# A change to a kernel

A Trainium2 kernel in Tile for eight cores. Each change is traced through the code before it is run; then its result is given, and at the end why.

## The inputs

From the reference program:

~~~python
kernel_name = 'mk_prb_d1_jaxref_r4_e2b38f'
~~~

The reference program's inputs, by name, type and shape, before any split over the cores:

~~~text
L0_attn_hidden_states: bfloat16 [2, 4096, 512]
L0_attn_Wq: bfloat16 [512, 512]
L0_attn_Wk: bfloat16 [512, 512]
L0_attn_Wv: bfloat16 [512, 512]
L0_attn_Wb: bfloat16 [512, 16]
L0_attn_o_norm_weight: bfloat16 [32]
L0_attn_Wo: bfloat16 [512, 512]
L0_ffn_gate_w: bfloat16 [512, 1536]
L0_ffn_up_w: bfloat16 [512, 1536]
L0_ffn_down_w: bfloat16 [1536, 512]
L0_ffn_gate_scale: bfloat16 [1536]
L0_ffn_up_scale: bfloat16 [1536]
L0_ffn_down_scale: bfloat16 [512]
~~~

## The kernel

This version passes the check below. Lines that stand in the diff are not repeated here, as marked.

~~~python
from concourse import mybir
# ... lines 2 to 7 stand in the diff
I16 = mybir.dt.int16
ALU = mybir.AluOpType
ACTF = mybir.ActivationFunctionType
AX = mybir.AxisListType
MESH = ("core_a", "core_b", "hbm")
GROUPS = [list(range(8))]
# ... lines 14 to 22 stand in the diff
    shape = list(a.shape)
    shape[axis] = n
    return a.to_broadcast(shape)
def rsqrt(nc, pool, x, n, tag):
    v = nc.vector
    y = pool.tile([128, n], F32, name=f"{tag}_y")
    t = pool.tile([128, n], F32, name=f"{tag}_t")
    v.tensor_single_scalar(out=t[:].bitcast(I32), in_=x[:].bitcast(I32), scalar=1, op=ALU.logical_shift_right)
    v.tensor_scalar(out=y[:].bitcast(I32), in0=t[:].bitcast(I32), scalar1=-1.0, scalar2=float(0x5F3759DF), op0=ALU.mult, op1=ALU.add)
    for _ in range(3):
        v.tensor_tensor(out=t[:], in0=y[:], in1=y[:], op=ALU.mult)
        v.tensor_tensor(out=t[:], in0=t[:], in1=x[:], op=ALU.mult)
        v.tensor_scalar(out=t[:], in0=t[:], scalar1=-0.5, scalar2=1.5, op0=ALU.mult, op1=ALU.add)
        v.tensor_tensor(out=y[:], in0=y[:], in1=t[:], op=ALU.mult)
    return y
def kernel(tc, ins, outs):
    nc = tc.nc
    out = outs[0]
# ... lines 41 to 66 stand in the diff
        mlow = const.tile([128, 32], BF, name="mlow")
        mupp = const.tile([128, 32], BF, name="mupp")
# ... lines 69 to 84 stand in the diff
        nc.vector.memset(ind32[:], 0.0)
# ... lines 86 to 150 stand in the diff
            for t in range(4):
                st = sm.tile([128, 6], F32, name="st")
                nc.vector.bn_stats(out=st[:], in_=xs[b * 4 + t][:])
                nc.vector.bn_aggr(out=mv[:, t, :], in_=st[:])
            ve = sm.tile([128, 4], F32, name="ve")
# ... lines 156 to 194 stand in the diff
                    PE.matmul(pz[:, t, :], xnT[:, k, b * 4 + t, :], wb[:, k, :], start=k == 0, stop=k == 3)
            th = sm.tile([128, 64], F32, name="th")
            nc.scalar.activation(th[:], pz[:].rearrange("p t h -> p (t h)"), ACTF.Tanh, scale=0.5)
            sx = sm.tile([128, 128], F32, name="sx")
            nc.vector.tensor_scalar(out=sx[:, 64:128], in0=th[:], scalar1=0.5, scalar2=0.5, op0=ALU.mult, op1=ALU.add)
            kraw = []
            for t in range(4):
# ... lines 202 to 211 stand in the diff
            rs = rsqrt(nc, sm, sx, 128, "kb")
            sqb = sm.tile([128, 64], F32, name="sqb")
            ksc = sm.tile([128, 64], F32, name="ksc")
            nc.vector.tensor_tensor(out=sqb[:], in0=sx[:, 64:128], in1=rs[:, 64:128], op=ALU.mult)
            nc.vector.tensor_tensor(out=ksc[:], in0=sqb[:], in1=rs[:, 0:64], op=ALU.mult)
# ... lines 217 to 228 stand in the diff
                                        in1=QIv[:, c, :, :, 1, :].rearrange("p t g i -> p (t g) i"), op=ALU.mult)
            pqs = ppb.tile([128, 16, 4], F32, name="pqs", tag="pb")
            for tg in range(16):
                PE.matmul(pqs[:, tg, :], qs[:, tg].rearrange("p c i -> p (c i)"), ind[:], start=True, stop=True)
# ... lines 233 to 308 stand in the diff
            for t in range(4):
                for hh in range(2):
                    pz_ = pps.tile([128, 8, 64], F32, name="pzg", tag="ps")
                    for h8 in range(8):
# ... lines 313 to 347 stand in the diff
                for g in range(4):
# ... lines 349 to 360 stand in the diff
                pq = pps.tile([128, 4, 4, 32], F32, name="pqe", tag="ps")
                for t in range(4):
# ... lines 363 to 369 stand in the diff
        az = allz[:].rearrange("p (r b g s) -> p r b g s", r=8, b=2, g=4)
        sall_ = t4("sall")
        sall = sall_[:].rearrange("p (r b g i) -> p r b g i", r=8, b=2, g=4)
        nc.gpsimd.memset(sall[:, 0], 0.0)
        nc.vector.tensor_copy(sall[:, 1], az[:, 0, :, :, 32:64])
        for j in range(1, 7):
            pj = pps.tile([128, 2, 4, 32], F32, name="pj", tag="ps")
            for b in range(2):
                for g in range(4):
                    for hq in range(4):
                        PE.matmul(pj[Q[hq], b, g, :], az[Q[hq], j, b, g, 0:32], sall[Q[hq], j, b, g, :], start=True, stop=True)
            nc.vector.tensor_tensor(out=sall[:, j + 1], in0=pj[:], in1=az[:, j, :, :, 32:64], op=ALU.add)
        ssel = const.tile([128, 2, 4, 32], BF, name="ssel")
# ... lines 383 to 391 stand in the diff
            OTv = OT[:].rearrange("p (t g c i) -> p t g c i", t=4, g=4, c=4)
            QEv = S["QE"][:].rearrange("p (c t g i) -> p c t g i", c=4, t=4, g=4)
            osq = work.tile([128, 16, 4, 32], BF, name="qs", bufs=1)
            for c in range(4):
                po = pps.tile([128, 4, 4, 32], F32, name="pot", tag="ps")
                for hq in range(4):
                    PE.matmul(po[Q[hq]].rearrange("p t g i -> p (t g i)"), i32t[Q[hq], :], S["O2"][Q[hq], c * 512:c * 512 + 512], start=True, stop=False)
                for t in range(4):
                    for g in range(4):
                        for hq in range(4):
                            PE.matmul(po[Q[hq], t, g, :], ZE[Q[hq], t * 4 + c, g, 32:64], QIv[Q[hq], c, t, g, 1, :], start=False, stop=False)
                for g in range(4):
# ... lines 404 to 411 stand in the diff
            r2 = sm.tile([128, 64], F32, name="r2")
            nc.vector.tensor_tensor(out=r2[:], in0=pos[:].rearrange("p a q -> p (a q)"), in1=S["qe"][:], op=ALU.add)
            rr = rsqrt(nc, sm, r2, 64, "ro")
            rb = work.tile([128, 64, 32], BF, name="rb", tag="qs", bufs=1)
            nc.vector.tensor_copy(rb[:], bc(rr[:], 2, 32))
            for g in range(4):
                pb = ppb.tile([128, 4, 128], F32, name="pbr", tag="pb")
                for t in range(4):
                    PE.matmul(pb[:, t, :], rb[:, (t * 4 + g) * 4:(t * 4 + g) * 4 + 4, :].rearrange("p a i -> p (a i)"), ident[:], start=True, stop=True)
# ... lines 421 to 437 stand in the diff
~~~

## The check

Each version is built for the chip and then run in the instruction-level simulator with its race detector on. The run must end, and the outputs must be finite and agree with the reference within bounds. A version can fail by a data race, a semaphore race, a deadlock, NaN or inf, wrong values, a read of memory that it has not written, or a refusal by the build. The simulator fills memory that was never written with NaN and refuses most reads of bytes that still belong to an earlier tile. Tile gives a tile its slot at its first write; tiles of one tag take their slots in the order in which the code first writes them, while other ready work may be reordered; a deadlock over slots is found when the kernel is built.

## Change 1, to the kernel above

~~~diff
--- before.py
+++ after.py
@@ -2,6 +2,8 @@
 import concourse.bass as bass
 from concourse.masks import make_identity
 from concourse.kernels.custom_comms.mesh import tile_mesh_allgather_device
+from concourse.kernels.custom_comms.operand import get_peer_info
+from concourse.libnrt import PhysicalAddress, logical_to_physical_core_id
 BF = mybir.dt.bfloat16
 F32 = mybir.dt.float32
 I32 = mybir.dt.int32
@@ -14,9 +16,10 @@
 def input_shard_spec():
     return {
         "L0_attn_hidden_states": (None, MESH, None),
-        "L0_ffn_gate_w": (MESH, None),
-        "L0_ffn_up_w": (MESH, None),
-        "L0_ffn_down_w": (MESH, None),
+        "L0_ffn_gate_w": (None, MESH),
+        "L0_ffn_up_w": (None, MESH),
+        "L0_ffn_down_w": (None, MESH),
+        "L0_ffn_down_scale": (MESH,),
     }
 def bc(ap, axis, n):
     a = ap.unsqueeze(axis)
@@ -41,26 +44,54 @@
     pid = nc.vector.partition_id()
     x_in = ins["L0_attn_hidden_states"]
     PE = nc.tensor
+    E = mybir.EngineType
     Q = [slice(32 * q, 32 * q + 32) for q in range(4)]
-    gs_d = nc.dram_tensor("ffn_gs", [98304], BF)
-    us_d = nc.dram_tensor("ffn_us", [98304], BF)
-    ds_d = nc.dram_tensor("ffn_ds", [98304], BF)
-    gf_d = nc.dram_tensor("ffn_gf", [8 * 98304], BF)
-    uf_d = nc.dram_tensor("ffn_uf", [8 * 98304], BF)
-    df_d = nc.dram_tensor("ffn_df", [8 * 98304], BF)
-    mine_d = nc.dram_tensor("out_mine", [1024, 512], BF)
-    every_d = nc.dram_tensor("out_every", [8 * 1024, 512], BF)
+    PAIRS = ((0, 1), (2, 3))
+    land = [nc.dram_tensor(f"land{t}", [8, 128, 512], BF) for t in range(8)]
     const = tc.sbuf_pool(name="const", bufs=1)
     sm = tc.sbuf_pool(name="small", bufs=2)
     work = tc.sbuf_pool(name="work", bufs=3)
     big = tc.sbuf_pool(name="bigp", bufs=1)
-    ppb = tc.psum_pool(name="ppb", bufs=4)
+    ppb = tc.psum_pool(name="ppb", bufs=2)
+    ppf = tc.psum_pool(name="ppf", bufs=1)
     pps = tc.psum_pool(name="pps", bufs=4)
-    with const as const, sm as sm, work as work, big as big, ppb as ppb, pps as pps:
+    with const as const, sm as sm, work as work, big as big, ppb as ppb, ppf as ppf, pps as pps:
         def t4(name):
-            return big.tile([128, 2048], BF, name=name, tag="t4", bufs=11)
+            return big.tile([128, 2048], BF, name=name, tag="t4", bufs=12)
         def t8(name):
-            return big.tile([128, 4096], BF, name=name, tag="t8", bufs=5)
+            return big.tile([128, 4096], BF, name=name, tag="t8", bufs=6)
+        def ps2(name, shape):
+            return [pps.tile(shape, F32, name=name, tag="ps") for _ in range(2)]
+        def evac(i, out, in_):
+            if i % 4 == 1:
+                nc.vector.tensor_copy(out, in_)
+            else:
+                nc.scalar.copy(out, in_)
+        xs = []
+        for t in range(8):
+            xt = const.tile([128, 512], BF, name=f"x{t}")
+            nc.sync.dma_start(out=xt[:], in_=x_in[t // 4, (t % 4) * 128:(t % 4) * 128 + 128, :])
+            xs.append(xt)
+        W = {}
+        for nm in ("k", "v", "q"):
+            W[nm] = t4("w" + nm)
+            nc.scalar.dma_start(out=W[nm][:].rearrange("p (k n) -> p k n", k=4),
+                                in_=ins["L0_attn_W" + nm].rearrange("(k p) n -> p k n", p=128))
+            if nm == "k":
+                wb = const.tile([128, 4, 16], BF, name="wb")
+                nc.scalar.dma_start(out=wb[:], in_=ins["L0_attn_Wb"].rearrange("(k p) n -> p k n", p=128))
+        gsh = t4("gsh")
+        ush = t4("ush")
+        dsh = t4("dsh")
+        dsc = sm.tile([128, 64], BF, name="dsc", bufs=1)
+        with nc.allow_non_contiguous_dma(reason="column shards"):
+            nc.gpsimd.dma_start(out=gsh[:, 0:768].rearrange("p (k n) -> p k n", k=4),
+                                in_=ins["L0_ffn_gate_w"].rearrange("(k p) n -> p k n", p=128))
+            nc.gpsimd.dma_start(out=ush[:, 0:768].rearrange("p (k n) -> p k n", k=4),
+                                in_=ins["L0_ffn_up_w"].rearrange("(k p) n -> p k n", p=128))
+            nc.gpsimd.dma_start(out=dsh[:, 0:768].rearrange("p (k n) -> p k n", k=12),
+                                in_=ins["L0_ffn_down_w"].rearrange("(k p) n -> p k n", p=128))
+            nc.gpsimd.dma_start(out=dsc[:], in_=ins["L0_ffn_down_scale"][:].partition_broadcast(128))
         ident = const.tile([128, 128], BF, name="ident")
         make_identity(nc, ident[:])
         i32t = const.tile([128, 32], BF, name="i32t")
@@ -69,16 +100,11 @@
         minc = const.tile([128, 32], BF, name="minc")
         for q in range(4):
             nc.vector.tensor_copy(i32t[Q[q], :], ident[Q[q], Q[q]])
-        for t, op, val in ((mlow, ALU.is_gt, -1.0), (mupp, ALU.is_lt, -1.0), (minc, ALU.is_le, 1.0)):
+        for t, val, cmp, step, mult in ((mlow, -1.0, ALU.is_gt, -1, 1), (mupp, -1.0, ALU.is_gt, 1, -1), (minc, 1.0, ALU.is_ge, 1, -1)):
             nc.gpsimd.memset(t[:], val)
             for q in range(4):
-                cmp, base, pat, mult = {
-                    ALU.is_gt: (ALU.is_gt, 0, [[-1, 32]], 1),
-                    ALU.is_lt: (ALU.is_gt, 0, [[1, 32]], -1),
-                    ALU.is_le: (ALU.is_ge, 0, [[1, 32]], -1),
-                }[op]
-                nc.gpsimd.affine_select(out=t[Q[q], :], in_=t[Q[q], :], compare_op=cmp, fill=0.0, base=base,
-                                        pattern=pat, channel_multiplier=mult)
+                nc.gpsimd.affine_select(out=t[Q[q], :], in_=t[Q[q], :], compare_op=cmp, fill=0.0, base=0,
+                                        pattern=[[step, 32]], channel_multiplier=mult)
         ind = const.tile([128, 4], BF, name="ind")
         ind32 = const.tile([128, 4], BF, name="ind32")
         nc.vector.memset(ind[:], 0.0)
@@ -86,65 +112,6 @@
         for q in range(4):
             nc.vector.memset(ind[Q[q], q:q + 1], 1.0)
             nc.vector.memset(ind32[Q[q], q:q + 1], 1.0 / 32)
-        xs = []
-        for t in range(8):
-            xt = work.tile([128, 512], BF, name="xt", bufs=4)
-            nc.sync.dma_start(out=xt[:], in_=x_in[t // 4, (t % 4) * 128:(t % 4) * 128 + 128, :])
-            xs.append(xt)
-        W = {}
-        for nm in ("q", "k", "v"):
-            W[nm] = t4("w" + nm)
-            nc.scalar.dma_start(out=W[nm][:].rearrange("p (k n) -> p k n", k=4),
-                                in_=ins["L0_attn_W" + nm].rearrange("(k p) n -> p k n", p=128))
-        wb = const.tile([128, 4, 16], BF, name="wb")
-        nc.scalar.dma_start(out=wb[:], in_=ins["L0_attn_Wb"].rearrange("(k p) n -> p k n", p=128))
-        gud = t4("gud")
-        dsh_ = t4("dsh")
-        gsh, ush = gud[:, 0:768], gud[:, 768:1536]
-        dsh = dsh_[0:96, 0:1024]
-        dsc = work.tile([96, 512], BF, name="dsc", tag="w1", bufs=10)
-        nc.gpsimd.dma_start(out=gsh, in_=ins["L0_ffn_gate_w"][:, :].flatten().rearrange("(p f) -> p f", p=128))
-        nc.gpsimd.dma_start(out=ush, in_=ins["L0_ffn_up_w"][:, :].flatten().rearrange("(p f) -> p f", p=128))
-        nc.gpsimd.dma_start(out=dsh, in_=ins["L0_ffn_down_w"][:, :].rearrange("(p r) n -> p (r n)", r=2))
-        nc.gpsimd.dma_start(out=dsc[:], in_=ins["L0_ffn_down_scale"][:].partition_broadcast(96))
-        for src, P, N, dst in ((gsh, 128, 768, gs_d), (ush, 128, 768, us_d), (dsh, 96, 1024, ds_d)):
-            e = dsh_[0:P, 1024:1024 + N] if P == 128 else gud[0:P, 0:N]
-            m_, s_ = t4("qm"), t4("qs")
-            m = m_[:].bitcast(F32)[:P, :N]
-            s = s_[:].bitcast(F32)[:P, :N]
-            nc.vector.tensor_single_scalar(out=e.bitcast(I16), in_=src.bitcast(I16), scalar=0x7F80, op=ALU.bitwise_and)
-            nc.vector.tensor_scalar(out=m, in0=e, scalar1=2.0 ** -6, scalar2=1.5 * 2.0 ** 20, op0=ALU.max, op1=ALU.mult)
-            nc.gpsimd.tensor_tensor(out=s, in0=m, in1=src, op=ALU.add)
-            nc.gpsimd.tensor_tensor(out=src, in0=s, in1=m, op=ALU.subtract)
-            if P == 96:
-                dv = src.rearrange("p (r n) -> p r n", r=2)
-                nc.gpsimd.tensor_tensor(out=dv, in0=dv, in1=bc(dsc[:], 1, 2), op=ALU.mult)
-            nc.gpsimd.dma_start(out=dst[:].rearrange("(p f) -> p f", p=P), in_=src)
-        for a, b in ((gf_d, gs_d), (uf_d, us_d), (df_d, ds_d)):
-            tile_mesh_allgather_device(tc, a[:], b[:], replica_groups=GROUPS)
-        wg = const.tile([128, 4, 1536], BF, name="wg")
-        wu = const.tile([128, 4, 1536], BF, name="wu")
-        wd = const.tile([128, 12, 512], BF, name="wd")
-        nc.sync.dma_start(out=wg[:], in_=gf_d[:].rearrange("(k p n) -> p k n", p=128, k=4))
-        nc.sync.dma_start(out=wu[:], in_=uf_d[:].rearrange("(k p n) -> p k n", p=128, k=4))
-        nc.sync.dma_start(out=wd[:], in_=df_d[:].rearrange("(k p n) -> p k n", p=128, k=12))
-        wo = const.tile([128, 4, 512], BF, name="wo")
-        onw = const.tile([128, 1], BF, name="onw")
-        onwf = const.tile([128, 1], F32, name="onwf")
-        nc.scalar.dma_start(out=wo[:], in_=ins["L0_attn_Wo"].rearrange("(k p) n -> p k n", p=128))
-        for q in range(4):
-            nc.scalar.dma_start(out=onw[Q[q], :], in_=ins["L0_attn_o_norm_weight"][:].unsqueeze(1))
-        nc.vector.tensor_copy(onwf[:], onw[:])
-        nc.vector.tensor_scalar(out=wo[:], in0=wo[:], scalar1=onwf[:], scalar2=None, op0=ALU.mult)
-        gsc = const.tile([128, 12], BF, name="gsc")
-        usc = const.tile([128, 12], BF, name="usc")
-        gscf = const.tile([128, 12], F32, name="gscf")
-        uscf = const.tile([128, 12], F32, name="uscf")
-        with nc.allow_non_contiguous_dma(reason="per-channel scales"):
-            nc.scalar.dma_start(out=gsc[:], in_=ins["L0_ffn_gate_scale"].rearrange("(m p) -> p m", p=128))
-            nc.scalar.dma_start(out=usc[:], in_=ins["L0_ffn_up_scale"].rearrange("(m p) -> p m", p=128))
-        nc.vector.tensor_copy(gscf[:], gsc[:])
-        nc.vector.tensor_copy(uscf[:], usc[:])
         xnT = const.tile([128, 4, 8, 128], BF, name="xnT")
         for b in range(2):
             mv = sm.tile([128, 4, 2], F32, name="mv")
@@ -156,39 +123,72 @@
             nc.vector.tensor_scalar(out=ve[:], in0=mv[:, :, 1], scalar1=1e-5, scalar2=None, op0=ALU.add)
             rstd = rsqrt(nc, sm, ve, 4, "ln")
             for t in range(4):
-                xn = work.tile([128, 512], BF, name="xn", tag="w1", bufs=10)
+                xn = work.tile([128, 512], BF, name="xn", bufs=2)
                 nc.vector.tensor_scalar(out=xn[:], in0=xs[b * 4 + t][:], scalar1=mv[:, t, 0:1], scalar2=rstd[:, t:t + 1],
                                         op0=ALU.subtract, op1=ALU.mult)
                 ps = ppb.tile([128, 4, 128], BF, name="pT", tag="pb")
                 for k in range(4):
                     PE.transpose(ps[:, k, :], xn[:, k * 128:k * 128 + 128], ident[:])
                 nc.scalar.copy(xnT[:, :, b * 4 + t, :], ps[:])
+        wg = const.tile([128, 4, 1536], BF, name="wg")
+        wu = const.tile([128, 4, 1536], BF, name="wu")
+        wd = const.tile([128, 8, 768], BF, name="wd")
+        for sh in (gsh, ush, dsh):
+            qm = t4("qm")
+            src, e, m = sh[:, 0:768], sh[:, 1024:1792], qm[:].bitcast(F32)[:, 0:768]
+            nc.vector.tensor_single_scalar(out=e.bitcast(I16), in_=src.bitcast(I16), scalar=0x7F80, op=ALU.bitwise_and)
+            nc.vector.tensor_scalar(out=m, in0=e, scalar1=2.0 ** -6, scalar2=1.5 * 2.0 ** 20, op0=ALU.max, op1=ALU.mult)
+            qs_ = t4("qsum")
+            s = qs_[:].bitcast(F32)[:, 0:768]
+            nc.gpsimd.tensor_tensor(out=s, in0=m, in1=src, op=ALU.add)
+            nc.gpsimd.tensor_tensor(out=src, in0=s, in1=m, op=ALU.subtract)
+        dv = dsh[:, 0:768].rearrange("p (k n) -> p k n", k=12)
+        nc.gpsimd.tensor_tensor(out=dv, in0=dv, in1=bc(dsc[:], 1, 12), op=ALU.mult)
+        wg5 = wg[:].rearrange("p k (r n) -> p k r n", r=8)
+        wu5 = wu[:].rearrange("p k (r n) -> p k r n", r=8)
+        with tc.collective(replica_groups=GROUPS, shared_outs=[wg[:], wu[:], wd[:]], sems=3) as cc:
+            for sem, dst, full, sh, pat in ((cc.sems[0], wg5, wg, gsh[:, 0:768].rearrange("p (k n) -> p k n", k=4), "R p k n -> S p k R n"),
+                                            (cc.sems[1], wu5, wu, ush[:, 0:768].rearrange("p (k n) -> p k n", k=4), "R p k n -> S p k R n"),
+                                            (cc.sems[2], wd[:], wd, dsh[:, 0:768], "R p f -> S p R f")):
+                inc = cc.remote_dma_broadcast_einops(dst, sh, remote_sem=sem, repeat=pat)
+                cc.wait_inc(sem, inc, acquire=[full[:]])
+        wdv = wd[:].rearrange("p r (k n) -> p k r n", k=12)
+        wo = const.tile([128, 4, 512], BF, name="wo")
+        onw = const.tile([128, 1], BF, name="onw")
+        onwf = const.tile([128, 1], F32, name="onwf")
+        nc.sync.dma_start(out=wo[:], in_=ins["L0_attn_Wo"].rearrange("(k p) n -> p k n", p=128))
+        for q in range(4):
+            nc.sync.dma_start(out=onw[Q[q], :], in_=ins["L0_attn_o_norm_weight"][:].unsqueeze(1))
+        gsc = const.tile([128, 12], BF, name="gsc")
+        usc = const.tile([128, 12], BF, name="usc")
+        gscf = const.tile([128, 12], F32, name="gscf")
+        uscf = const.tile([128, 12], F32, name="uscf")
+        with nc.allow_non_contiguous_dma(reason="per-channel scales"):
+            nc.sync.dma_start(out=gsc[:], in_=ins["L0_ffn_gate_scale"].rearrange("(m p) -> p m", p=128))
+            nc.sync.dma_start(out=usc[:], in_=ins["L0_ffn_up_scale"].rearrange("(m p) -> p m", p=128))
+        nc.gpsimd.tensor_copy(gscf[:], gsc[:])
+        nc.gpsimd.tensor_copy(uscf[:], usc[:])
+        nc.gpsimd.tensor_copy(onwf[:], onw[:])
+        nc.gpsimd.tensor_scalar(out=wo[:], in0=wo[:], scalar1=onwf[:], scalar2=None, op0=ALU.mult)
         fuse = const.tile([128, 12, 1024], BF, name="fuse")
         def ffn_gate_up(m, b):
-            pg = ppb.tile([128, 512], F32, name="pg", tag="pb")
-            pu = ppb.tile([128, 512], F32, name="pu", tag="pb")
+            pg = ppf.tile([128, 512], F32, name="pg")
+            pu = ppf.tile([128, 512], F32, name="pu")
             for p_, w_ in ((pg, wg), (pu, wu)):
                 for k in range(4):
                     PE.matmul(p_[:], w_[:, k, m * 128:m * 128 + 128], xnT[:, k, b * 4:b * 4 + 4, :], start=k == 0, stop=k == 3)
-            sg = work.tile([128, 512], BF, name="sg", tag="w1", bufs=10)
+            sg = work.tile([128, 512], BF, name="sg", bufs=2)
             nc.scalar.activation(sg[:], pg[:], ACTF.Silu, scale=gscf[:, m:m + 1])
             nc.vector.scalar_tensor_tensor(out=fuse[:, m, b * 512:b * 512 + 512], in0=pu[:], scalar=uscf[:, m:m + 1], in1=sg[:],
                                            op0=ALU.mult, op1=ALU.mult)
         send = const.tile([128, 2, 4, 64], BF, name="send")
-        ST = []
-        for b in range(2):
-            S = {}
-            ST.append(S)
+        ST = [{}, {}]
+        def attn(b):
+            S = ST[b]
             QI = t8("QI"); KL = t8("KL")
             QIv = QI[:].rearrange("p (c t g s i) -> p c t g s i", c=4, t=4, g=4, s=2)
             KLv = KL[:].rearrange("p (s t h i) -> p s t h i", s=2, t=4, h=16)
             S.update(QI=QI, QIv=QIv)
-            ZE = big.tile([128, 17, 4, 64], BF, name="ZE", tag="ZE", bufs=2)
-            S["ZE"] = ZE
-            nc.gpsimd.memset(ZE[:], 0.0)
-            nc.gpsimd.tensor_copy(ZE[:, 0, :, 0:32], bc(i32t[:], 1, 4))
-            for c in range(4):
-                nc.gpsimd.tensor_copy(QIv[:, c, :, :, 0, :], i32t[:].unsqueeze(1).unsqueeze(1).to_broadcast([128, 4, 4, 32]))
             pz = ppb.tile([128, 4, 16], F32, name="pz", tag="pb")
             for t in range(4):
                 for k in range(4):
@@ -202,10 +202,10 @@
                 pk = ppb.tile([128, 512], F32, name="pk", tag="pb")
                 for k in range(4):
                     PE.matmul(pk[:], xnT[:, k, b * 4 + t, :], W["k"][:, k * 512:k * 512 + 512], start=k == 0, stop=k == 3)
-                kr = work.tile([128, 512], BF, name="kr", tag="w1", bufs=10)
+                kr = work.tile([128, 512], BF, name="kr", bufs=4)
                 nc.scalar.copy(kr[:], pk[:])
-                ks = work.tile([128, 512], F32, name="ks", bufs=2)
-                nc.gpsimd.tensor_tensor(out=ks[:], in0=kr[:], in1=kr[:], op=ALU.mult)
+                ks = work.tile([128, 512], BF, name="ks", bufs=2)
+                nc.scalar.activation(ks[:], pk[:], ACTF.Square)
                 nc.vector.tensor_reduce(out=sx[:, t * 16:t * 16 + 16], in_=ks[:].rearrange("p (h d) -> p h d", d=32), axis=AX.X, op=ALU.add)
                 kraw.append(kr)
             nc.vector.tensor_scalar(out=sx[:, 0:64], in0=sx[:, 0:64], scalar1=1e-24, scalar2=None, op0=ALU.max)
@@ -217,12 +217,64 @@
             for t in range(4):
                 nc.vector.tensor_tensor(out=KLv[:, 0, t], in0=kraw[t][:].rearrange("p (h d) -> p h d", d=32),
                                         in1=bc(ksc[:, t * 16:t * 16 + 16], 2, 32), op=ALU.mult)
+            KT = t4("KT")
+            KTv = KT[:].rearrange("p (t g c i) -> p t g c i", t=4, g=4, c=4)
+            for t in range(4):
+                ps = ppb.tile([128, 4, 128], BF, name="pT", tag="pb")
+                for g in range(4):
+                    PE.transpose(ps[:, g, :], KL[:, t * 512 + g * 128:t * 512 + g * 128 + 128], ident[:])
+                evac(t, KT[:, t * 512:t * 512 + 512], ps[:].rearrange("p g n -> p (g n)"))
+            yield
+            N = t4("N"); M = t4("M")
+            for pr in PAIRS:
+                pa = ps2("pa", [128, 16, 32])
+                for t in range(4):
+                    for g in range(4):
+                        for c in range(4):
+                            for j, hq in enumerate(pr):
+                                PE.matmul(pa[j][Q[c], t * 4 + g, :], KTv[Q[hq], t, g, c, :], KTv[Q[hq], t, g, c, :], start=True, stop=True)
+                for j, hq in enumerate(pr):
+                    sl = slice(hq * 512, hq * 512 + 512)
+                    nc.vector.tensor_tensor(out=N[:, sl].rearrange("p (a i) -> p a i", i=32), in0=pa[j][:], in1=bc(mlow[:], 1, 16), op=ALU.mult)
+                    nc.vector.tensor_tensor(out=M[:, sl].rearrange("p (a i) -> p a i", i=32), in0=pa[j][:], in1=bc(mupp[:], 1, 16), op=ALU.mult)
+            yield
+            def mm_op(lhsT, rhs, flip, name, acc=None):
+                o = t4(name)
+                for pr in PAIRS:
+                    p_ = ps2("pi", [128, 512])
+                    if flip:
+                        if acc is not None:
+                            for bq in range(4):
+                                for j, a in enumerate(pr):
+                                    PE.matmul(p_[j][Q[bq], :], i32t[Q[a], :], acc[Q[a], bq * 512:bq * 512 + 512], start=True, stop=False)
+                        for s_ in range(16):
+                            for bq in range(4):
+                                for j, a in enumerate(pr):
+                                    sl = slice(bq * 512 + s_ * 32, bq * 512 + s_ * 32 + 32)
+                                    PE.matmul(p_[j][Q[bq], s_ * 32:s_ * 32 + 32], lhsT[Q[a], sl], rhs[Q[a], sl], start=acc is None,
+                                              stop=acc is None or s_ == 15)
+                    else:
+                        for j, a in enumerate(pr):
+                            for s_ in range(16):
+                                for q in range(4):
+                                    sl = slice(a * 512 + s_ * 32, a * 512 + s_ * 32 + 32)
+                                    PE.matmul(p_[j][Q[q], s_ * 32:s_ * 32 + 32], lhsT[Q[q], sl], rhs[Q[q], sl], start=True, stop=True)
+                    for j, a in enumerate(pr):
+                        evac(a, o[:, a * 512:a * 512 + 512], p_[j][:])
+                return o
+            N2 = mm_op(M, N, False, "N2")
+            M2 = mm_op(N, M, False, "M2")
+            T0 = t4("T0")
+            nc.vector.tensor_tensor(out=T0[:].rearrange("p (a i) -> p a i", i=32), in0=N[:].rearrange("p (a i) -> p a i", i=32),
+                                    in1=bc(i32t[:], 1, 64), op=ALU.add)
+            yield
+            for c in range(4):
+                nc.gpsimd.tensor_copy(QIv[:, c, :, :, 0, :], i32t[:].unsqueeze(1).unsqueeze(1).to_broadcast([128, 4, 4, 32]))
             for g in range(4):
                 pq = ppb.tile([128, 512], F32, name="pq", tag="pb")
                 for k in range(4):
                     PE.matmul(pq[:], W["q"][:, k * 512 + g * 128:k * 512 + g * 128 + 128], xnT[:, k, b * 4:b * 4 + 4, :], start=k == 0, stop=k == 3)
-                for t in range(4):
-                    nc.scalar.copy(QIv[:, :, t, g, 1, :], pq[:, t * 128:t * 128 + 128].rearrange("p (c i) -> p c i", c=4))
+                nc.scalar.copy(QIv[:, :, :, g, 1, :].rearrange("p c t i -> p t c i"), pq[:].rearrange("p (t c i) -> p t c i", t=4, c=4))
             qs = work.tile([128, 16, 4, 32], BF, name="qs", bufs=1)
             for c in range(4):
                 nc.gpsimd.tensor_tensor(out=qs[:, :, c], in0=QIv[:, c, :, :, 1, :].rearrange("p t g i -> p (t g) i"),
@@ -233,76 +285,42 @@
             qe = sm.tile([128, 64], F32, name="qeps")
             nc.vector.tensor_scalar(out=qe[:], in0=pqs[:].rearrange("p a q -> p (a q)"), scalar1=1e-24, scalar2=32.0 * 1e-5, op0=ALU.max, op1=ALU.mult)
             S["qe"] = qe
+            yield
+            N4 = mm_op(M2, N2, True, "N4")
+            M4 = mm_op(N2, M2, True, "M4")
+            T1 = mm_op(M2, T0, True, "T1", acc=T0)
+            yield
             V = t4("V")
-            S["V"] = V
             for t in range(4):
                 pv = ppb.tile([128, 512], F32, name="pv", tag="pb")
                 for k in range(4):
                     PE.matmul(pv[:], xnT[:, k, b * 4 + t, :], W["v"][:, k * 512:k * 512 + 512], start=k == 0, stop=k == 3)
-                vr = work.tile([128, 512], BF, name="vr", tag="w1", bufs=10)
+                vr = work.tile([128, 512], BF, name="vr", bufs=2)
                 nc.scalar.activation(vr[:], pv[:], ACTF.Silu)
                 nc.gpsimd.tensor_tensor(out=V[:, t * 512:t * 512 + 512].rearrange("p (h d) -> p h d", d=32),
                                         in0=vr[:].rearrange("p (h d) -> p h d", d=32), in1=bc(sqb[:, t * 16:t * 16 + 16], 2, 32), op=ALU.mult)
-            KT = t4("KT")
-            KTv = KT[:].rearrange("p (t g c i) -> p t g c i", t=4, g=4, c=4)
-            for t in range(4):
-                ps = ppb.tile([128, 4, 128], BF, name="pT", tag="pb")
-                for g in range(4):
-                    PE.transpose(ps[:, g, :], KL[:, t * 512 + g * 128:t * 512 + g * 128 + 128], ident[:])
-                nc.vector.tensor_copy(KT[:, t * 512:t * 512 + 512], ps[:].rearrange("p g n -> p (g n)"))
-            N = t4("N"); M = t4("M")
-            for hq in range(4):
-                pa = pps.tile([128, 16, 32], F32, name="pa", tag="ps")
-                for t in range(4):
-                    for g in range(4):
-                        for c in range(4):
-                            PE.matmul(pa[Q[c], t * 4 + g, :], KTv[Q[hq], t, g, c, :], KTv[Q[hq], t, g, c, :], start=True, stop=True)
-                sl = slice(hq * 512, hq * 512 + 512)
-                nc.vector.tensor_tensor(out=N[:, sl].rearrange("p (a i) -> p a i", i=32), in0=pa[:], in1=bc(mlow[:], 1, 16), op=ALU.mult)
-                nc.vector.tensor_tensor(out=M[:, sl].rearrange("p (a i) -> p a i", i=32), in0=pa[:], in1=bc(mupp[:], 1, 16), op=ALU.mult)
-            for hq in range(4):
-                pl = pps.tile([128, 16, 32], F32, name="pl", tag="ps")
-                for t in range(4):
-                    for g in range(4):
-                        for c in range(4):
-                            PE.matmul(pl[Q[c], t * 4 + g, :], KTv[Q[hq], t, g, c, :], QIv[Q[hq], c, t, g, 1, :], start=True, stop=True)
-                nc.vector.tensor_tensor(out=KLv[:, 1].rearrange("p t (g q) i -> p (t g) q i", q=4)[:, :, hq, :], in0=pl[:],
-                                        in1=bc(minc[:], 1, 16), op=ALU.mult)
-            def mm_op(lhsT, rhs, flip, name, acc=None):
-                o = t4(name)
-                for a in range(4):
-                    p_ = pps.tile([128, 512], F32, name="pi", tag="ps")
-                    if flip:
-                        if acc is not None:
-                            for bq in range(4):
-                                PE.matmul(p_[Q[bq], :], i32t[Q[a], :], acc[Q[a], bq * 512:bq * 512 + 512], start=True, stop=False)
-                        for s_ in range(16):
-                            for bq in range(4):
-                                sl = slice(bq * 512 + s_ * 32, bq * 512 + s_ * 32 + 32)
-                                PE.matmul(p_[Q[bq], s_ * 32:s_ * 32 + 32], lhsT[Q[a], sl], rhs[Q[a], sl], start=acc is None,
-                                          stop=acc is None or s_ == 15)
-                    else:
-                        for s_ in range(16):
-                            for q in range(4):
-                                sl = slice(a * 512 + s_ * 32, a * 512 + s_ * 32 + 32)
-                                PE.matmul(p_[Q[q], s_ * 32:s_ * 32 + 32], lhsT[Q[q], sl], rhs[Q[q], sl], start=True, stop=True)
-                    nc.scalar.copy(o[:, a * 512:a * 512 + 512], p_[:])
-                return o
-            T0 = t4("T0")
-            nc.vector.tensor_tensor(out=T0[:].rearrange("p (a i) -> p a i", i=32), in0=N[:].rearrange("p (a i) -> p a i", i=32),
-                                    in1=bc(i32t[:], 1, 64), op=ALU.add)
-            N2 = mm_op(M, N, False, "N2")
-            M2 = mm_op(N, M, False, "M2")
-            T1 = mm_op(M2, T0, True, "T1", acc=T0)
-            N4 = mm_op(M2, N2, True, "N4")
-            M4 = mm_op(N2, M2, True, "M4")
-            T2 = mm_op(M4, T1, True, "T2", acc=T1)
+            yield
             N8 = mm_op(M4, N4, True, "N8")
             M8 = mm_op(N4, M4, True, "M8")
+            T2 = mm_op(M4, T1, True, "T2", acc=T1)
+            yield
+            for pr in PAIRS:
+                pl = ps2("pl", [128, 16, 32])
+                for t in range(4):
+                    for g in range(4):
+                        for c in range(4):
+                            for j, hq in enumerate(pr):
+                                PE.matmul(pl[j][Q[c], t * 4 + g, :], KTv[Q[hq], t, g, c, :], QIv[Q[hq], c, t, g, 1, :], start=True, stop=True)
+                for j, hq in enumerate(pr):
+                    nc.vector.tensor_tensor(out=KLv[:, 1].rearrange("p t (g q) i -> p (t g) q i", q=4)[:, :, hq, :], in0=pl[j][:],
+                                            in1=bc(minc[:], 1, 16), op=ALU.mult)
+            yield
+            M16 = mm_op(N8, M8, True, "M16")
             T3 = mm_op(M8, T2, True, "T3", acc=T2)
-            M16 = mm_op(N8, M8, True, "M16")
+            yield
             T = mm_op(M16, T3, True, "T4", acc=T3)
             Tv = T[:].rearrange("p (q t g i) -> p q t g i", q=4, t=4, g=4)
+            yield
             ZG = t8("ZG")
             ZGv = ZG[:].rearrange("p (t h s) -> p t h s", t=4, h=16)
             Vv = V[:].rearrange("p (t h i) -> p t h i", t=4, h=16)
@@ -313,35 +331,35 @@
                         h = hh * 8 + h8
                         for c in range(4):
                             PE.matmul(pz_[Q[c], h8, :], Tv[Q[c], h % 4, t, h // 4, :], KLv[Q[c], :, t, h, :], start=True, stop=True)
-                    nc.scalar.copy(ZGv[:, t, hh * 8:hh * 8 + 8, :], pz_[:])
-            for c in range(4):
-                pe = pps.tile([128, 4, 4, 32], F32, name="pe", tag="ps")
+                    evac(t * 2 + hh, ZGv[:, t, hh * 8:hh * 8 + 8, :], pz_[:])
+            yield
+            ZE = big.tile([128, 17, 4, 64], BF, name="ZE", tag="ZE", bufs=2)
+            S["ZE"] = ZE
+            nc.gpsimd.memset(ZE[:, :, :, 0:32], 0.0)
+            nc.gpsimd.memset(ZE[:, 0, :, 32:64], 0.0)
+            nc.gpsimd.tensor_copy(ZE[:, 0, :, 0:32], bc(i32t[:], 1, 4))
+            for pr in PAIRS:
+                pe = ps2("pe", [128, 4, 4, 32])
                 for t in range(4):
                     for g in range(4):
                         for hq in range(4):
                             h = g * 4 + hq
-                            PE.matmul(pe[Q[hq], t, g, :], ZGv[Q[c], t, h, 0:32], Vv[Q[c], t, h, :], start=True, stop=True)
-                for t in range(4):
-                    nc.scalar.copy(ZE[:, 1 + t * 4 + c, :, 32:64], pe[:, t])
+                            for j, c in enumerate(pr):
+                                PE.matmul(pe[j][Q[hq], t, g, :], ZGv[Q[c], t, h, 0:32], Vv[Q[c], t, h, :], start=True, stop=True)
+                for j, c in enumerate(pr):
+                    evac(0, ZE[:, 1 + c:17:4, :, 32:64], pe[j][:])
                 for t2 in range(2):
-                    pf = pps.tile([128, 2, 4, 64], F32, name="pf", tag="ps")
+                    pf = ps2("pf", [128, 2, 4, 64])
                     for t in range(2):
                         for g in range(4):
                             for hq in range(4):
                                 h = g * 4 + hq
-                                PE.matmul(pf[Q[hq], t, g, :], KLv[Q[c], 0, t2 * 2 + t, h, :], ZGv[Q[c], t2 * 2 + t, h, :], start=True, stop=True)
-                    qi = QI[:, c * 1024 + t2 * 512:c * 1024 + t2 * 512 + 512]
-                    nc.vector.tensor_tensor(out=qi, in0=qi, in1=pf[:].rearrange("p t g s -> p (t g s)"), op=ALU.subtract)
-            O2 = t4("O2")
-            S["O2"] = O2
-            for c in range(4):
-                po = pps.tile([128, 4, 4, 32], F32, name="po", tag="ps")
-                for t in range(4):
-                    for g in range(4):
-                        for hq in range(4):
-                            h = g * 4 + hq
-                            PE.matmul(po[Q[hq], t, g, :], Vv[Q[c], t, h, :], ZGv[Q[c], t, h, 32:64], start=True, stop=True)
-                nc.scalar.copy(O2[:, c * 512:c * 512 + 512], po[:].rearrange("p t g i -> p (t g i)"))
+                                for j, c in enumerate(pr):
+                                    PE.matmul(pf[j][Q[hq], t, g, :], KLv[Q[c], 0, t2 * 2 + t, h, :], ZGv[Q[c], t2 * 2 + t, h, :], start=True, stop=True)
+                    for j, c in enumerate(pr):
+                        qi = QI[:, c * 1024 + t2 * 512:c * 1024 + t2 * 512 + 512]
+                        nc.vector.tensor_tensor(out=qi, in0=qi, in1=pf[j][:].rearrange("p t g s -> p (t g s)"), op=ALU.subtract)
+                yield
             for n in range(16):
                 t, c = n // 4, n % 4
                 psn = pps.tile([128, 4, 64], F32, name="psn", tag="ps")
@@ -349,12 +367,30 @@
                     for hq in range(4):
                         PE.matmul(psn[Q[hq], g, :], QIv[Q[hq], c, t, g, 0, :], ZE[Q[hq], n, g, :], start=True, stop=True)
                 nc.vector.tensor_tensor(out=ZE[:, n + 1], in0=psn[:], in1=ZE[:, n + 1], op=ALU.add)
+                yield
             pt = sm.tile([128, 128], BF, name="pt")
             ptt = sm.tile([128, 128], BF, name="ptt")
             nc.vector.tensor_copy(pt[:].rearrange("p (g i) -> p g i", g=4), ZE[:, 16, :, 0:32])
             nc.vector.transpose(out=ptt[:], in_=pt[:])
             nc.vector.tensor_copy(send[:, b, :, 0:32], ptt[:].rearrange("p (g i) -> p g i", g=4))
             nc.vector.tensor_copy(send[:, b, :, 32:64], ZE[:, 16, :, 32:64])
+            yield
+            S.update(ZGv=ZGv, Vv=Vv)
+        def attn_late(b):
+            S = ST[b]
+            QIv, ZE, ZGv, Vv = S["QIv"], S["ZE"], S["ZGv"], S["Vv"]
+            O2 = t4("O2")
+            S["O2"] = O2
+            for pr in PAIRS:
+                po = ps2("po", [128, 4, 4, 32])
+                for t in range(4):
+                    for g in range(4):
+                        for hq in range(4):
+                            h = g * 4 + hq
+                            for j, c in enumerate(pr):
+                                PE.matmul(po[j][Q[hq], t, g, :], Vv[Q[c], t, h, :], ZGv[Q[c], t, h, 32:64], start=True, stop=True)
+                for j, c in enumerate(pr):
+                    evac(c, O2[:, c * 512:c * 512 + 512], po[j][:].rearrange("p t g i -> p (t g i)"))
             QE = t4("QE")
             S["QE"] = QE
             for c in range(4):
@@ -363,7 +399,12 @@
                     for g in range(4):
                         for hq in range(4):
                             PE.matmul(pq[Q[hq], t, g, :], ZE[Q[hq], t * 4 + c, g, 0:32], QIv[Q[hq], c, t, g, 1, :], start=True, stop=True)
-                nc.scalar.copy(QE[:, c * 512:c * 512 + 512], pq[:].rearrange("p t g i -> p (t g i)"))
+                evac(c, QE[:, c * 512:c * 512 + 512], pq[:].rearrange("p t g i -> p (t g i)"))
+        gens = [attn(0), attn(1)]
+        while gens:
+            for g_ in list(gens):
+                if next(g_, "end") == "end":
+                    gens.remove(g_)
         allz = t8("allz")
         tile_mesh_allgather_device(tc, allz[:].rearrange("p (r f) -> p r f", r=8), send[:].rearrange("p b g s -> p (b g s)"),
                                    "R p f -> S p R f", replica_groups=GROUPS)
@@ -383,9 +424,10 @@
         nc.vector.tensor_copy(ssel[:].rearrange("p b g i -> p (b g i)"),
                               sall_[:][:, bass.ds(pid * 256, 256)])
         for b in range(2):
+            attn_late(b)
+        for b in range(2):
             for m in range(12):
                 ffn_gate_up(m, b)
-        for b in range(2):
             S = ST[b]
             QIv, ZE = S["QIv"], S["ZE"]
             OT = t4("OT")
@@ -404,8 +446,8 @@
                     for hq in range(4):
                         PE.matmul(po[Q[hq], :, g, :], ssel[Q[hq], b, g, :], QEv[Q[hq], c, :, g, :], start=False, stop=g == 3)
                 oc = OTv[:, :, :, c, :].rearrange("p t g i -> p (t g) i")
-                nc.scalar.copy(oc, po[:].rearrange("p t g i -> p (t g) i"))
-                nc.gpsimd.tensor_tensor(out=osq[:, :, c, :], in0=oc, in1=oc, op=ALU.mult)
+                nc.scalar.activation(osq[:, :, c, :], po[:].rearrange("p t g i -> p (t g) i"), ACTF.Square)
+                nc.vector.tensor_copy(oc, po[:].rearrange("p t g i -> p (t g) i"))
             pos = ppb.tile([128, 16, 4], F32, name="pos", tag="pb")
             for tg in range(16):
                 PE.matmul(pos[:, tg, :], osq[:, tg].rearrange("p c i -> p (c i)"), ind32[:], start=True, stop=True)
@@ -421,17 +463,29 @@
                 ov = OTv[:, :, g].rearrange("p t c i -> p t (c i)")
                 nc.vector.tensor_tensor(out=ov, in0=pb[:], in1=ov, op=ALU.mult)
             for t in range(4):
-                xt = work.tile([128, 512], BF, name="xt", bufs=4)
-                nc.sync.dma_start(out=xt[:], in_=x_in[b, t * 128:t * 128 + 128, :])
+                xt = xs[b * 4 + t]
                 py = ppb.tile([128, 512], F32, name="py", tag="pb")
                 for m in range(12):
-                    PE.matmul(py[:], fuse[:, m, b * 512 + t * 128:b * 512 + t * 128 + 128], wd[:, m, :], start=m == 0, stop=False)
+                    PE.matmul(py[:].rearrange("p (r n) -> p r n", r=8), fuse[:, m, b * 512 + t * 128:b * 512 + t * 128 + 128], wdv[:, m], start=m == 0, stop=False)
                 for g in range(4):
                     PE.matmul(py[:], OTv[:, t, g].rearrange("p c i -> p (c i)"), wo[:, g, :], start=False, stop=g == 3)
-                ot = work.tile([128, 512], BF, name="ot", tag="w1", bufs=10)
-                nc.vector.tensor_tensor(out=ot[:], in0=py[:], in1=xt[:], op=ALU.add)
-                nc.sync.dma_start(out=mine_d[b * 512 + t * 128:b * 512 + t * 128 + 128, :], in_=ot[:])
-        tile_mesh_allgather_device(tc, every_d[:], mine_d[:], replica_groups=GROUPS)
-        ev = every_d[:].rearrange("(r b n) d -> r b n d", r=8, b=2)
-        for b in range(2):
-            nc.sync.dma_start(out=out[b].rearrange("(r n) d -> r n d", r=8), in_=ev[:, b])
+                nc.vector.tensor_tensor(out=xt[:], in0=py[:], in1=xt[:], op=ALU.add)
+        with tc.collective(replica_groups=GROUPS, shared_outs=[l[:, :, :] for l in land], sems=8) as cc:
+            for arm in tc.SwitchCoreId([E.Pool, E.SP], n=128):
+                r = arm.logical % 8
+                core = [PhysicalAddress.from_phys(logical_to_physical_core_id(arm.logical - r + k), node_id=arm.node_id_4) for k in range(8)]
+                if r:
+                    info = get_peer_info(arm.pa, core[0])
+                    for t in range(8):
+                        cc.remote_dma(land[t][r], xs[t][:], remote_sem=cc.sems[t], pid=info.peer_pid, routing_id=info.peer_routing_id,
+                                      dma_engine_mask=info.peer_dma_mask)
+                else:
+                    total = sum(get_peer_info(core[k], core[0]).peer_dma_mask.bit_count() for k in range(1, 8))
+                    cc.wait_entry_barrier(synchronizes=[l[:, :, :] for l in land])
+                    for t in range(8):
+                        cc.wait_inc(cc.sems[t], total, acquire=[land[t][:, :, :]])
+                    for t in range(8):
+                        b, n0 = t // 4, (t % 4) * 128
+                        nc.sync.dma_start(out=out[b, n0:n0 + 128, :], in_=xs[t][:])
+                        ov = out[b].rearrange("(r q p) d -> q r p d", r=8, q=4)
+                        nc.sync.dma_start(out=ov[t % 4, 1:8], in_=land[t][1:8])
~~~

### Trace

1. Hunks in order.
   - Imports: `get_peer_info`, `PhysicalAddress` and `logical_to_physical_core_id` are added.
   - Shard spec: gate, up and down weights become column shards, and the down scale is sharded.
   - Pools: DRAM `land` replaces the gather buffers. `ppb` goes from 4 to 2, `ppf` is new with 1, `t4` goes from 11 to 12, `t8` from 5 to 6. `ps2`, `evac`, eight constant `x{t}` tiles and the `gsh`, `ush`, `dsh`, `dsc` loads are added.
   - Masks: the loop is rewritten.
   - Weights: the old load, quantize and gather block goes. Quantization now follows the layer norm, and a broadcast collective writes `wg`, `wu`, `wd`.
   - FFN: `pg`, `pu` move to `ppf`. `sg`, `xn`, `kr`, `vr` get their own tags in place of `w1`.
   - Attention: it becomes two interleaved generators with row groups in pairs. O2 and QE move to `attn_late`.
   - Tail: squares on the scalar engine, residual from `xs`, and a remote gather to core 0.

2. Masks. Old `mupp` used `is_gt` with pattern `[[1, 32]]` and multiplier -1. The new tuple gives `ALU.is_gt, 1, -1`. `minc` gives `ALU.is_ge, 1, -1`, and `mlow` keeps -1 and 1. All three are unchanged in meaning.

3. Weight shapes. A gate shard is [512, 192], so k=4 and n=192 give 768 columns. `wg5` has r=8 and n=192, which is 1536. A down shard is [1536, 64], with k=12 and n=64, again 768. `wdv[:, m]` is [128, 8, 64], matched by `py[:].rearrange("p (r n) -> p r n", r=8)`. `dsc` holds 64 values broadcast over k, so each output column gets its own scale. The algebra agrees with the old row-sharded form.

4. Could the `t4` order deadlock at 12 slots?
   - Startup: three `W` and three shard tiles make 6, and `qm` with `qsum` makes 8 at the first trip.
   - After the collective and both KT stages, Wv, Wq, KT0 and KT1 are live. N and M of both batches make 8.
   - N2, M2 and T0 of batch 0 bring 11, then N and M die, leaving 9. Batch 1 reaches at most 12.
   - After the query stage Wq is dead and 9 remain. N4, M4 and T1 reach at most 12.
   - V0 and V1 reach 11, and with Wv dead 10 remain. N8 and M8 reach 12. N4 dies after `M8 = mm_op(N4, M4, ...)`, so T2 fits at 12.
   - KT dies at `pl`, and later stages need fewer.
   
   The count closes exactly at `bufs=12`.

5. `t8`: KL0, KL1, QI0, QI1, ZG0 and ZG1 fill six slots. `allz` is the seventh. QI and ZG are still needed by `attn_late`, but the last KL reads are the `pf` matmuls, before `allz`. So two slots are free. `ZE` has two tiles for two slots.

6. PSUM space. `ppb` 2, `pg` 1, `pu` 1 and `pps` 4 make 8 banks. Every [128, 512] fp32 tile is 2 KiB, one bank. This fits.

7. Do paired row groups write one bank? The PSUM page of the Trainium skill says that writes from different row tiles of one tiling mode into one bank and quadrant at the same time collide. In `pa[j][Q[c], ...]` with `KTv[Q[hq], ...]`, j selects the tile by hq, so each bank sees a single row group. The flip form of `mm_op` does the same by `a`, and `pe`, `pf`, `po` by `c`. The non-flip form writes quadrant q from row group q. The concern closes on the `[j]` index.

8. Does `ZE` hold unwritten bytes? The memsets cover columns 0:32 of all 17 entries and 32:64 of entry 0. `ZE[:, 1 + c:17:4, :, 32:64]` writes entries 1,5,9,13 for c=0 and 4,8,12,16 for c=3. All of 1 to 16 are written before the `n` loop.

9. Generator end. `S.update(ZGv=ZGv, Vv=Vv)` follows the last yield and runs on the call that returns "end", so `attn_late` finds both. `sqb` and `qeps` each have two allocations and two slots. `kr` needs four at a time and has four.

10. SBUF space. The change adds a `t4` slot, a `t8` slot and eight constant x tiles, so the bytes per partition are added.
    - `t4` 12 × 4096 = 49152.
    - `t8` 6 × 8192 = 49152.
    - `ZE` 2 × 17 × 4 × 64 × 2 = 17408.
    - `fuse` 24576; `wg`, `wu`, `wd` 3 × 12288 = 36864.
    - `xnT` 8192; `x0` to `x7` 8192; `wo` 4096.
    - `qs` tag 4096.
    
    Running total: 201728.

11. The rest of `work`: `xn` 2048, `kr` 4096, `ks` 2048, `vr` 2048, `sg` 2048, together 12288. The total is 214016. `send` 1024 and `ssel` 512 give 215552. Small constants (`ident`, masks, `wb`, scales) add about 800. The `small` pool: `th` 512, `sx` 1024, `kb` pair 2048, `sqb`, `ksc`, `qeps` 1536, `pt` and `ptt` 1024, `r2` 512, `ro` pair 1024, `dsc` 128 and about 300 of tiny tiles, near 8100. The sum is near 224500 bytes, about 219 KiB.

12. What is the limit? The SBUF page of the Trainium skill gives 224 KiB active per partition and about 208 KiB (212992 bytes) usable once the 16 KiB descriptor scratch is reserved. The kernel issues GpSimd DMAs, which use that scratch. The total exceeds it by about 11.5 KB, and step 10 with the rest of `work` already exceeds it.

13. Is this sum contradicted by the passing kernel? There `t4` 45056, `t8` 40960, `ZE` 17408, `fuse` 24576, weights 36864, `xnT` 8192, `wo` 4096, `xt` 4096, `w1` 10240, `ks` 4096 and `qs` 4096 make 199680. Adding `send`, `ssel`, small constants and the `small` pool gives about 210100. That is under 212992 by nearly 3 KB, so the same accounting admits the old code and refuses the new one. All pools are opened in one `with`, so none reuses another's bytes on the printed lines.

14. Final gather. Cores 1 to 7 send `xs[t]` to `land[t][r]`, and core 0 waits `total` on `cc.sems[t]`, one semaphore per t. It reads `land[t][1:8]`, so the unwritten `land[t][0]` is not read. `ov[t % 4, 1:8]` places rows r·512 + q·128, as before. Only core 0 writes `out`; whether other cores' outputs are compared is not printed.

15. Weighing. Slot counts, banks, shapes and first writes close. The space sum does not: about 219 KiB is asked for against 208 KiB. That would be met at build time, before any run. What remains open is whether the scratch is reserved in full in this build, since the sum would fit the 224 KiB that exist physically. The forecast is a refusal for space.

Verdict before the run: the build refuses it (chance of passing: 42 in 100).

### Result

The version was refused by the build.

~~~text
ValueError: Not enough space for pool "bigp" with 113 kb per partition, max_allocated=0 in MemoryType.SB. There was 101.46875 kb per partition left
Pool allocated at kernel.py:69
~~~

## Trying a fix

Steps 10 to 12 found it. The message's 113 kb is `t4` 49152, `t8` 49152 and `ZE` 17408; 101.46875 kb remained beside the other pools. The repair must free 11808 bytes: `x0` to `x7` give 8192, and `xn`, `vr`, `sg` on one tag give 4096.

~~~diff
--- before.py
+++ after.py
@@ -70,5 +70,7 @@
         xs = []
         for t in range(8):
-            xt = const.tile([128, 512], BF, name=f"x{t}")
+            if t % 4 == 0:
+                xb = t4("xb")
+            xt = xb[:, (t % 4) * 512:(t % 4) * 512 + 512]
             nc.sync.dma_start(out=xt[:], in_=x_in[t // 4, (t % 4) * 128:(t % 4) * 128 + 128, :])
             xs.append(xt)
@@ -124,5 +126,5 @@
             rstd = rsqrt(nc, sm, ve, 4, "ln")
             for t in range(4):
-                xn = work.tile([128, 512], BF, name="xn", bufs=2)
+                xn = work.tile([128, 512], BF, name="xn", tag="w1", bufs=2)
                 nc.vector.tensor_scalar(out=xn[:], in0=xs[b * 4 + t][:], scalar1=mv[:, t, 0:1], scalar2=rstd[:, t:t + 1],
                                         op0=ALU.subtract, op1=ALU.mult)
@@ -178,5 +180,5 @@
                 for k in range(4):
                     PE.matmul(p_[:], w_[:, k, m * 128:m * 128 + 128], xnT[:, k, b * 4:b * 4 + 4, :], start=k == 0, stop=k == 3)
-            sg = work.tile([128, 512], BF, name="sg", bufs=2)
+            sg = work.tile([128, 512], BF, name="sg", tag="w1", bufs=2)
             nc.scalar.activation(sg[:], pg[:], ACTF.Silu, scale=gscf[:, m:m + 1])
             nc.vector.scalar_tensor_tensor(out=fuse[:, m, b * 512:b * 512 + 512], in0=pu[:], scalar=uscf[:, m:m + 1], in1=sg[:],
@@ -296,5 +298,5 @@
                 for k in range(4):
                     PE.matmul(pv[:], xnT[:, k, b * 4 + t, :], W["v"][:, k * 512:k * 512 + 512], start=k == 0, stop=k == 3)
-                vr = work.tile([128, 512], BF, name="vr", bufs=2)
+                vr = work.tile([128, 512], BF, name="vr", tag="w1", bufs=2)
                 nc.scalar.activation(vr[:], pv[:], ACTF.Silu)
                 nc.gpsimd.tensor_tensor(out=V[:, t * 512:t * 512 + 512].rearrange("p (h d) -> p h d", d=32),
@@ -464,5 +466,9 @@
                 nc.vector.tensor_tensor(out=ov, in0=pb[:], in1=ov, op=ALU.mult)
             for t in range(4):
-                xt = xs[b * 4 + t]
+                if t == 0:
+                    xr = t4("xr")
+                xt = xr[:, t * 512:t * 512 + 512]
+                nc.sync.dma_start(out=xt[:], in_=x_in[b, t * 128:t * 128 + 128, :])
+                xs[b * 4 + t] = xt
                 py = ppb.tile([128, 512], F32, name="py", tag="pb")
                 for m in range(12):
~~~

The patch frees 12288 bytes, 480 more than needed. At startup `t4` holds two x tiles, three weights, three shards and up to four quantizer tiles; x dies before attention, whose count still peaks at 12. In the tail many `t4` slots are free for `xr`. Each `w1` tile is consumed at once. The remaining risk is a second fault in the collectives or the slot order that the space refusal hid. Chance of passing: 66 in 100.

The patched version passed the check.

The pass confirms that bytes were the fault and that `t4` at 12 and `t8` at 6 build even with the x tiles among them; the patched version was not run on a chip. The patch cures the fault. It gives up the residual kept from the first load, which is loaded again as before the change, and the separate `xn`, `vr`, `sg` slots. No hunk was tested alone. `ks` could join `w1` for another 2048 bytes.

## Why change 1 failed

What decides is that all pools opened in one `with` share the partition's bytes: those of `const`, `small` and `work` are taken when `bigp` asks for its own. The Trainium skill's SBUF page puts the usable part at about 208 KiB. Before the change, 11 and 5 slots and four rotating `xt` tiles kept the sum below it. The change adds 4096 bytes for `t4`, 8192 for `t8` and 4096 for the x tiles, and takes 2048 from `ks`. Splitting `w1` adds nothing: its ten slots were 10240 bytes, as much as `xn`, `kr`, `vr` and `sg` take on their own tags.

On a chip. The build refuses this version, so no program exists and nothing reaches a chip.

The trace in hindsight. The forecast was right. Steps 10 to 12 decided it. The trace's total near 224500 bytes exceeds about 212,800 by about 11,700, against a true shortfall of 11808; the message does not itemise the other pools, but the hundred or so bytes between are of the size that the trace's rounded small tiles could account for. Step 15's doubt, whether the scratch is reserved in full, is settled in substance: with about 208 KiB the remaining pools come to about 108,900 bytes, and the trace's items give about 108,800. Step 13's finding that the old code fits under 212992 agrees with its passing. Steps 4 and 5 are compatible with the patched version, which keeps 12 and 6 slots.

To carry over. When a change adds slots to large tags and turns rotating tiles into constant ones, add up every SBUF pool in bytes per partition against the roughly 208 KiB that are usable, not the 224 KiB that are physically active.
